# A change to a kernel

A Trainium2 kernel in raw Bass. Each change is traced through the code before it is run; then its result is given, and at the end why.

## The inputs

From the reference program:

~~~python
kernel_name = 'mk_cond_seq_d4_seqx_r8_44e1ef'
~~~

The reference program's inputs, by name, type and shape:

~~~text
x: float32 [8, 256, 128]
cond_2048: float32 [8, 256]
mask_BxSx1_fk1: float32 [8, 256, 1]
mask_BxS_ik0: int32 [8, 256]
mask_BxS_ff1: float32 [8, 256]
L0_cond_ln_w: float32 [128]
L0_cond_ln_b: float32 [128]
L0_cond_Wq: float32 [128, 128]
L0_cond_bq: float32 [128]
L0_cond_Wk: float32 [128, 128]
L0_cond_bk: float32 [128]
L0_cond_Wv: float32 [128, 128]
L0_cond_bv: float32 [128]
L0_cond_W_emb: float32 [256, 256]
L0_cond_b_emb: float32 [256]
L0_cond_ln2_w: float32 [128]
L0_cond_ln2_b: float32 [128]
L0_cond_W_out: float32 [128, 128]
L0_cond_b_out: float32 [128]
L1_cond_norm_scale: float32 [128]
L1_cond_norm_bias: float32 [128]
L1_cond_Wq: float32 [128, 128]
L1_cond_bq: float32 [128]
L1_cond_Wk: float32 [128, 128]
L1_cond_bk: float32 [128]
L1_cond_Wv: float32 [128, 128]
L1_cond_bv: float32 [128]
L1_cond_film_emb_W: float32 [256, 256]
L1_cond_film_emb_b: float32 [256]
L1_cond_film_norm_scale: float32 [128]
L1_cond_film_norm_bias: float32 [128]
L1_cond_film_out_W: float32 [128, 128]
L1_cond_film_out_b: float32 [128]
L2_cond_ln_g: float32 [128]
L2_cond_ln_b: float32 [128]
L2_cond_ada_w: float32 [384, 256]
L2_cond_ada_b: float32 [384]
L2_cond_in_proj_w: float32 [512, 128]
L2_cond_conv_w: float32 [256, 4]
L2_cond_conv_b: float32 [256]
L2_cond_x_proj_w: float32 [96, 256]
L2_cond_dt_proj_w: float32 [256, 64]
L2_cond_dt_proj_b: float32 [256]
L2_cond_A_log: float32 [256, 16]
L2_cond_D_param: float32 [256]
L2_cond_out_proj_w: float32 [128, 256]
L3_cond_norm_w: float32 [128]
L3_cond_norm_b: float32 [128]
L3_cond_q_w: float32 [128, 128]
L3_cond_q_b: float32 [128]
L3_cond_k_w: float32 [128, 128]
L3_cond_k_b: float32 [128]
L3_cond_v_w: float32 [128, 128]
L3_cond_v_b: float32 [128]
L3_cond_emb_w: float32 [256, 256]
L3_cond_emb_b: float32 [256]
L3_cond_sb_norm_w: float32 [128]
L3_cond_sb_norm_b: float32 [128]
L3_cond_out_w: float32 [128, 128]
L3_cond_out_b: float32 [128]
~~~

## The kernel

This version passes the check below. Parts that the changes do not touch are left out, as marked.

~~~python
import concourse.bass as bass
from concourse import mybir
from contextlib import ExitStack
B, T, D, TE = 8, 256, 128, 256
N = B * T
HALVES = 2
NH = N // HALVES
BH = B // HALVES
TILES = NH // 128
BANK = 512
DI, NS, RANK, TAPS = 256, 16, 64, 4
CH = DI // 128
HEADS = (8, 16, 16)
# ... lines 14 to 24 left out
    at, out = 0, {}
# ... lines 26 to 29 left out
def cond_seq_kernel(nc, a_x, a_cond, a_w0, a_w1, a_w2, a_dtp, a_convt, a_cols, a_rows, a_keep0, a_mask1, a_keep3,
# ... lines 31 to 34 left out
    with ctx:
        def sb(name, shape, dt=f32, on=ctx):
            return on.enter_context(nc.sbuf_tensor(name, shape, dt))
        def ps(name, shape, dt=f32, on=ctx):
            return on.enter_context(nc.psum_tensor(name, shape, dt))
        def sem(name, on=ctx):
            return on.enter_context(nc.semaphore(name))
# ... lines 42 to 66 left out
        ones = sb("ones", [3, 128], bf16)
# ... lines 68 to 77 left out
        semb = sb("semb", [D, 2 * B])
        with ExitStack() as on:
            s_cols, s_w0, s_w1, s_w2, s_x = (sem(n, on) for n in ("s_cols", "s_w0", "s_w1", "s_w2", "s_x"))
            s_m = sem("s_m", on)
            s_cst, s_pool, s_dve = sem("s_cst", on), sem("s_pool", on), sem("s_dve", on)
            s_ce, s_semb, s_fold, s_folded = (sem(n, on) for n in ("s_ce", "s_semb", "s_fold", "s_folded"))
            s_keepT = sem("s_keepT", on)
# ... lines 85 to 92 left out
            s_mpart, s_bpart, s_rows = sem("s_mpart", on), sem("s_bpart", on), sem("s_rows", on)
# ... lines 94 to 101 left out
            def _(sp):
                sp.dma_start(cols[:, :], a_cols).then_inc(s_cols, 16)
                sp.dma_start(cond[:, :], a_cond).then_inc(s_cols, 16)
                sp.dma_start(rows[:, :], a_rows).then_inc(s_cols, 16)
                sp.dma_start(w0[:, :], a_w0).then_inc(s_w0, 16)
                sp.dma_start(xT[:, :], a_x).then_inc(s_x, 16)
                sp.dma_start(w1[:, :], a_w1).then_inc(s_w1, 16)
                sp.dma_start(w2[:, :], a_w2).then_inc(s_w2, 16)
                sp.dma_start(dtp[:, :], a_dtp).then_inc(s_w2, 16)
                sp.wait_ge(s_mpart, 1)
# ... lines 112 to 115 left out
                for i in range(3):
                    sp.wait_ge(s_bpart, i + 1)
                    for j in range(3):
                        sp.dma_start(brow[i][j:j + 1, :], bpart[j][:, i * 3 * D:(i + 1) * 3 * D]).then_inc(s_rows, 16)
                sp.wait_ge(s_rows, 16 * 18)
                sp.wait_ge(s_x, 16)
                sp.wait_ge(s_w2, 32)
            @block.gpsimd
            def _(pool):
# ... lines 125 to 129 left out
                pool.memset(ones[:, :], 1.0).then_inc(s_cst, 1)
# ... lines 131 to 211 left out
            def _(pe):
# ... lines 213 to 220 left out
                for name, w, i in layers:
# ... lines 222 to 226 left out
                    for part in range(2):
                        for c in range(2):
                            last = pe.matmul(Pemb[i][:, part * B:(part + 1) * B],
                                             mat("emb" + name, c, 256)[:, part * 128:(part + 1) * 128],
                                             semb[:, c * B:(c + 1) * B], start=(c == 0), stop=(c == 1))
                    if i == 2:
                        for part, src in ((0, 1), (1, 0), (2, 2)):
                            for c in range(2):
                                last = pe.matmul(Pemb[3][:, part * B:(part + 1) * B],
                                                 mat("ada", c, 384)[:, src * 128:(src + 1) * 128],
                                                 semb[:, c * B:(c + 1) * B], start=(c == 0), stop=(c == 1))
# ... lines 238 to 241 left out
        s_layer = {n: sem(f"l_{n}") for n in attention_steps}
        def attention_layer(i):
# ... lines 244 to 247 left out
            with ExitStack() as on:
# ... lines 249 to 257 left out
                qs, qT, vk = pair("qs", [128, NH]), pair("qT", [D, NH]), pair("vk", [128, NH])
# ... lines 259 to 263 left out
                def toks(h):
                    return slice(h * NH, (h + 1) * NH)
                block = on.enter_context(nc.Block())
                @block.tensor
                def _(pe):
# ... lines 269 to 291 left out
                    for h in two:
                        pe.wait_ge(s["ek"], BH * (before + h + 1))
# ... lines 294 to 309 left out
                    for h in two:
                        pe.wait_ge(s["vk"], before + h + 1)
# ... lines 312 to 337 left out
                def _(act):
# ... lines 339 to 368 left out
                    for h in two:
                        act.wait_ge(s["h"], BH * (before + h + 1))
# ... lines 371 to 373 left out
                def _(dve):
# ... lines 375 to 386 left out
                    for h in two:
# ... lines 388 to 391 left out
                        dve.tensor_tensor(qs[h][:, :].rearrange("p (g w) -> p g w", w=hw), qv,
                                          qmax[h][:, :].unsqueeze(2).to_broadcast([128, TILES * heads, hw]),
                                          ALU.subtract).then_inc(s["qs"], 1)
# ... lines 395 to 400 left out
                    for h in two:
                        dve.wait_ge(s["v"], before + h + 1)
                        dve.tensor_tensor(vk[h][:, :].rearrange("p (t d) -> p t d", d=D),
                                          Pa[h][:, :].rearrange("p (t d) -> p t d", d=D),
                                          keep[i][:, h * TILES:(h + 1) * TILES].unsqueeze(2).to_broadcast([128, TILES, D]),
                                          ALU.mult).then_inc(s["vk"], 1)
                        dve.wait_ge(s["ek"], BH * (before + h + 1))
# ... lines 408 to 421 left out
                    for h in two:
# ... lines 423 to 429 left out
                        else:
                            dve.tensor_copy(attc[h][:, :], Pa[h][:, BANK:BANK + BH * D]).then_inc(s["attcr"], 1)
# ... lines 432 to 467 left out
        def mamba_projections(u, zs, dt, dtu, bc, sel, acoef, dskip):
            with ExitStack() as on:
# ... lines 470 to 472 left out
                s = {n: sem(f"m_{n}", on) for n in names}
# ... lines 474 to 489 left out
                def toks(h):
                    return slice(h * NH, (h + 1) * NH)
# ... lines 492 to 495 left out
                def _(sp):
                    sp.dma_start(wb[:, :], a_convt.to_broadcast([D, TAPS * DI])).then_inc(s["wb"], 16)
                    sp.wait_ge(s["wb"], 16)
                @block.gpsimd
                def _(pool):
# ... lines 501 to 524 left out
                    for h in two:
                        for c in range(CH):
                            k = h * CH + c + 1
                            pool.wait_ge(s["lab"], k)
                            pool.wait_ge(s["mx"], k)
                            pool.tensor_tensor(dt[c][:, toks(h)], dt[c][:, toks(h)], dtu[c][:, toks(h)], ALU.add).then_inc(s["dt"], 1)
                            pool.wait_ge(s["dt"], k)
                            pool.tensor_tensor(dtu[c][:, toks(h)], dt[c][:, toks(h)], u[c][:, toks(h)], ALU.mult).then_inc(s["dtu"], 1)
                            pool.wait_ge(s["dtu"], k)
                            pool.memset(dt[c][:, toks(h)].rearrange("p (b t) -> p b t", t=T)[:, :, 0:1], 1e37).then_inc(s["dtA"], 1)
                @block.tensor
                def _(pe):
# ... lines 537 to 540 left out
                    for h in two:
                        wide(Pa[h], center[:, :], xT[:, toks(h)]).then_inc(s["mean"], 1)
# ... lines 543 to 547 left out
                    for h in two:
                        pe.wait_ge(s["xn"], BH * (h + 1))
# ... lines 550 to 586 left out
                def _(act):
# ... lines 588 to 597 left out
                    for h in two:
                        for c in range(CH):
                            act.wait_ge(s["u"], h * CH + c + 1)
                            act.activation(u[c][:, toks(h)], P[h][c][:, :], ACT.Tanh, bias=cbh[:, c:c + 1]).then_inc(s["tu"], 1)
                    for h in two:
                        for c in range(CH):
                            act.wait_ge(s["zp"], h * CH + c + 1)
                            act.activation(zs[c][:, toks(h)], P[h][c][:, :], ACT.Tanh).then_inc(s["tz"], 1)
# ... lines 606 to 609 left out
                    for h in two:
                        for c in range(CH):
                            k = h * CH + c + 1
                            act.wait_ge(s["dtp"], k)
                            act.activation(dt[c][:, toks(h)], P[h][c][:, :], ACT.Abs, bias=col(f"dtb_{c}")).then_inc(s["ab"], 1)
                            act.wait_ge(s["ab"], k)
                            act.activation(dt[c][:, toks(h)], dt[c][:, toks(h)], ACT.Exp, scale=-1.0).then_inc(s["eab"], 1)
                            act.wait_ge(s["eab"], k)
                            act.activation(dt[c][:, toks(h)], dt[c][:, toks(h)], ACT.Ln, bias=one[:, :]).then_inc(s["lab"], 1)
                @block.vector
                def _(dve):
# ... lines 621 to 644 left out
                    for h in two:
                        k = h + 1
                        dve.wait_ge(s["bcp"], k)
                        dve.tensor_copy(bc[:, toks(h)], Pb[h][:, :]).then_inc(s["bc1"], 1)
                        dve.wait_ge(s["bc1"], k)
                        dve.tensor_tensor(tmp[h][64:128, :], Pb[h][64:128, :], bc[64:128, toks(h)], ALU.subtract).then_inc(s["r1"], 1)
                        dve.wait_ge(s["r1"], k)
                        dve.tensor_copy(bc[64:128, toks(h)], tmp[h][64:128, :]).then_inc(s["bc2"], 1)
                        dve.wait_ge(s["bc2"], k)
                        dve.tensor_tensor(tmp[h][96:128, :], tmp[h][96:128, :], bc[96:128, toks(h)], ALU.subtract).then_inc(s["r2"], 1)
                        dve.wait_ge(s["r2"], k)
                        dve.tensor_copy(bc[96:128, toks(h)], tmp[h][96:128, :]).then_inc(s["bc3"], 1)
                    for h in two:
                        for c in range(CH):
                            dve.wait_ge(s["ab"], h * CH + c + 1)
                            dve.tensor_scalar(dtu[c][:, toks(h)], P[h][c][:, :], col(f"dtb_{c}"), 0.0, ALU.add,
                                              ALU.max).then_inc(s["mx"], 1)
        def mamba_scan(u, zs, dt, dtu, bc, sel, acoef, dskip):
            with ExitStack() as on:
                (s_b, s_c, s_dA, s_bu, s_h, s_ccopy, s_hc, s_y, s_ym, s_skip, s_o, s_x) = (
                    sem(f"v_{n}", on) for n in "b c dA bu h ccopy hc y ym skip o x".split())
# ... lines 666 to 673 left out
                def toks(h):
                    return slice(h * NH, (h + 1) * NH)
# ... lines 676 to 730 left out
                def _(act):
                    def decay(n, at, parity, first, *_):
                        for c in range(CH):
                            if not first:
                                act.wait_ge(s_h, (at - 2) * CH + c + 1)
                            act.activation(dA[parity][c][:, :], dt[c][:, toks(half[0])], ACT.Exp,
                                           scale=acoef[:, bass.ds(n + c * NS, 1)]).then_inc(s_dA, 1)
                        act.wait_ge(s_c, at + 1)
                        if not first:
# ... lines 740 to 746 left out
                def _(dve):
                    def scan(n, at, parity, first, *_):
                        dve.wait_ge(s_b, at + 1)
                        for c in range(CH):
                            if not first:
                                dve.wait_ge(s_h, (at - 2) * CH + c + 1)
                            dve.tensor_tensor(bu[parity][c][:, :], dtu[c][:, toks(half[0])], Pbb[:, :], ALU.mult).then_inc(s_bu, 1)
                        for c in range(CH):
                            dve.wait_ge(s_dA, at * CH + c + 1)
                            dve.wait_ge(s_bu, at * CH + c + 1)
                            if not first:
# ... lines 758 to 761 left out
                    for h in two:
                        half[0] = h
                        steps(dve, h, scan)
                        for c in range(CH):
                            dve.wait_ge(s_y, ((h + 1) * NS - 1) * CH + c + 1)
                            dve.tensor_tensor(ym[c][:, toks(h)], Py[c][:, :], zs[c][:, toks(h)], ALU.mult).then_inc(s_ym, 1)
                    for h in two:
                        dve.wait_ge(s_o, h + 1)
                        for b in range(BH):
                            xb = xT[:, (h * BH + b) * T:(h * BH + b + 1) * T]
                            dve.scalar_tensor_tensor(xb, (Pbb, Pcb)[h][:, b * T:(b + 1) * T],
                                                     gate[:, h * BH + b:h * BH + b + 1], xb, ALU.mult, ALU.add).then_inc(s_x, 1)
                @block.gpsimd
                def _(pool):
                    def times_c(n, at, parity, first, *_):
                        pool.wait_ge(s_ccopy, at + 1)
                        for c in range(CH):
                            pool.wait_ge(s_h, at * CH + c + 1)
                            if not first:
# ... lines 781 to 785 left out
        H3 = HEADS[2]
        W3 = D // H3
        QPARTS, KPARTS = (0, 0, 0, 1, 1, 2), (0, 1, 2, 0, 1, 0)
        MASK_AT, MAX_AT = 64, 96
        KMAX, KEXP = MASK_AT + 3, MAX_AT + 3
        VW = 32
        def softmax_layer():
# ... lines 793 to 818 stand in the diff
                    return slice(h * NH, (h + 1) * NH)
                block = on.enter_context(nc.Block())
                @block.sync
                def _(sp):
                    for h in two:
# ... lines 824 to 833 stand in the diff
                    for p in range(2):
                        for st in (qst[p], kst[p]):
                            pool.memset(st[:, :, :].bitcast(f32), 0.0).then_inc(s["zero"], 1)
                        pool.memset(vs[p][:, :, :, :], 0.0).then_inc(s["zero"], 1)
                    pool.wait_ge(s["zero"], 6)
                    at = 0
                    for p in range(2):
                        for rows_of_ones in (qst[p][MASK_AT:KMAX, :, :], kst[p][MAX_AT:KEXP, :, :], vs[p][:, :, :, W3:W3 + 1]):
                            if at:
                                pool.wait_ge(s["ones"], at)
                            pool.memset(rows_of_ones, 1.0).then_inc(s["ones"], 1)
                            at += 1
                @block.tensor
                def _(pe):
# ... lines 848 to 851 left out
                    for h in two:
                        wide(Pa[h], center[:, :], xT[:, toks(h)]).then_inc(s["mean"], 1)
# ... lines 854 to 861 left out
                    for h in two:
                        pe.wait_ge(s["r1"], h + 1)
                        for t in range(TILES):
                            pe.matmul(Pa[h][:, t * D:(t + 1) * D], z[h][:, t * 128:(t + 1) * 128], wqkv[2][:, 2 * D:3 * D],
                                      start=True, stop=False)
                            last = pe.matmul(Pa[h][:, t * D:(t + 1) * D], ones[:, :], brow[2][:, 2 * D:3 * D],
# ... lines 868 to 870 left out
                def _(act):
# ... lines 872 to 879 left out
                    qk = (("q", Pa, 0, "r1"), ("k", Pb, 1, "kr1"))
                    for h in two:
                        for n, P, bias, _ in qk:
                            act.wait_ge(s[n], h + 1)
                            act.activation(part[n][0][:, toks(h)], P[h][:, :], ACT.Identity,
                                           bias=bfold[2][:, bias:bias + 1]).then_inc(s[n + "1"], 1)
                        for n, _, _, r in qk:
                            act.wait_ge(s[r], h + 1)
                            act.activation(part[n][1][:, toks(h)], left[n][h][:, :], ACT.Copy).then_inc(s[n + "2"], 1)
                @block.vector
                def _(dve):
# ... lines 891 to 893 left out
                    for h in two:
                        for n, P, bias, r in (("q", Pa, 0, "r1"), ("k", Pb, 1, "kr1")):
                            dve.wait_ge(s[n + "1"], h + 1)
                            dve.scalar_tensor_tensor(left[n][h][:, :], P[h][:, :], bfold[2][:, bias:bias + 1],
                                                     part[n][0][:, toks(h)], ALU.add, ALU.subtract).then_inc(s[r], 1)
                        for n in "qk":
                            dve.wait_ge(s[n + "2"], h + 1)
                            dve.tensor_tensor(part[n][2][:, toks(h)], left[n][h][:, :], part[n][1][:, toks(h)],
                                              ALU.subtract).then_inc(s[n + "3"], 1)
                    for h in two:
                        dve.wait_ge(s["v"], h + 1)
# ... lines 905 to 913 stand in the diff
            with ExitStack() as on:
                s_ld = [[sem(f"t_ld{p}_{i}", on) for i in range(2)] for p in range(2)]
                (s_vs, s_s1, s_mx, s_s2, s_e, s_pv, s_ev, s_t1, s_rc, s_t1d, s_t2, s_t2d, s_nm, s_nmc, s_np, s_nz, s_neg) = (
                    sem(f"t_{n}", on) for n in "vs s1 mx s2 e pv ev t1 rc t1d t2 t2d nm nmc np nz neg".split())
                E = [sb(f"E{p}", [128, 4, 2, T], f32, on) for p in range(2)]
                yraw = [sb(f"yraw{p}", [128, 4, T], f32, on) for p in range(2)]
# ... lines 920 to 928 stand in the diff
                Pm = ps("Pm", [128, BANK], f32, on)
                def steps(eng, body):
                    body(0, 0, True, False)
                    body(1, 1, False, False)
                    with eng.Fori(2, B - 3, 2) as b:
                        for p in range(2):
                            body(b + p, p, False, False)
                    body(B - 2, 0, False, False)
                    body(B - 1, 1, False, True)
                block = on.enter_context(nc.Block())
                @block.sync
                def _(sp):
                    def load(b, p, i):
                        heads = slice(i * HALF, (i + 1) * HALF)
                        one = bass.ds(b, 1)
                        at = 0
                        for j, times in ((0, 3), (1, 2), (2, 1)):
                            src = q_parts[one, j, :, heads, :].rearrange("o c h t -> o c (h t)")
                            sp.dma_start(qst[p][at:at + times * W3, heads, :],
                                         src.to_broadcast([times, W3, HALF * T])).then_inc(s_ld[p][i], 16)
                            at += times * W3
                        at = 0
                        for times in (3, 2, 1):
                            src = k_parts[one, 0:times, :, heads, :].rearrange("o j c h t -> (o j c) (h t)")
                            sp.dma_start(kst[p][at:at + times * W3, heads, :], src).then_inc(s_ld[p][i], 16)
# ... lines 954 to 980 stand in the diff
                        pool.tensor_copy(vs[p][:, :, :, 0:W3], vc[:, bass.ds(b * 2, 2), :].rearrange(
                            "p t (h w) -> p t h w", w=W3)).then_inc(s_vs, 1)
                    for p in range(2):
                        copy_v(p, p)
                    with pool.Fori(2, B - 1, 2) as b:
                        for p in range(2):
                            pool.wait_ge(s_pv, (b + (p - 1)) * SETS)
                            copy_v(b + p, p)
                @block.tensor
                def _(pe):
                    def scores_for_max(at, h, p, wait):
                        if wait:
                            pe.wait_ge(s_mx, at * H3 + (h - 1))
                        for nt in range(2):
# ... lines 995 to 1007 stand in the diff
                        if st == 0:
                            pe.wait_ge(s_vs, b + 1)
                            if not first:
                                pe.wait_ge(s_ev, b * 2)
                        if st == SETS // 2:
                            pe.wait_ge(s_ev, b * 2 + 1)
                        for mt in range(2):
                            for g in range(4):
                                last = pe.matmul(PV[32 * g:32 * g + VW, st % 2, :], vs[p][:, mt, 4 * st + g, :],
                                                 E[st % 2][:, g, mt, :], start=(mt == 0), stop=(mt == 1))
                        last.then_inc(s_pv, 1)
                    def to_tokens(b, p, nt, last=False):
                        if nt == 0:
                            pe.wait_ge(s_ev, b * 2 + 2)
# ... lines 1022 to 1043 stand in the diff
                                h = 2 * j + i
# ... lines 1045 to 1081 stand in the diff
                        act.wait_ge(s_pv, b * SETS + (half + 1) * SETS // 2)
                        act.activation(yraw[p][:, 2 * half:2 * half + 2, :], PV[:, :, :], ACT.Copy).then_inc(s_ev, 1)
                    def body(b, p, first, last_of_all):
                        for j in range(PAIRS):
                            act.wait_ge(s_s2, b * PAIRS + (j + 1))
                            st = j // 2
                            if j % 2 == 0 and (st >= 2 or not first):
# ... lines 1089 to 1091 left out
                            if j == 0 and not first:
                                out_of_psum(b - 1, 1 - p, 1)
                            if j == 4:
                                out_of_psum(b, p, 0)
                    steps(act, body)
                    out_of_psum(B - 1, 1, 1)
                @block.vector
                def _(dve):
# ... lines 1100 to 1120 stand in the diff
                        dve.reciprocal(rec[p][:, nt, :], v[:, :, W3]).then_inc(s_rc, 1)
                        dve.wait_ge(s_rc, b * 2 + (nt + 1))
                        dve.tensor_tensor(ytok[p][:, nt, :].rearrange("p (h w) -> p h w", w=W3), v[:, :, 0:W3],
                                          rec[p][:, nt, :].unsqueeze(2).to_broadcast([128, H3, W3]), ALU.mult).then_inc(s_t1d, 1)
                    def features_out(b):
# ... lines 1126 to 1153 stand in the diff
                    features_out(B - 1)
        def softmax_output(yT):
            with ExitStack() as on:
                s = s_layer
                before = 2 * HALVES
                s_stored = sem("s_stored", on)
                two = range(HALVES)
                def pair(n, shape):
                    return [sb(f"o{n}_{h}", shape, f32, on) for h in two]
# ... lines 1163 to 1165 left out
                def toks(h):
                    return slice(h * NH, (h + 1) * NH)
                block = on.enter_context(nc.Block())
                @block.sync
                def _(sp):
                    for h in two:
                        sp.wait_ge(s["x"], before + h + 1)
                        sp.dma_start(out[:, toks(h)], xT[:, toks(h)]).then_inc(s_stored, 16)
                    sp.wait_ge(s_stored, 16 * HALVES)
                @block.tensor
                def _(pe):
# ... lines 1177 to 1180 left out
                    for h in two:
                        wide(Pa[h], center[:, :], yT[:, toks(h)]).then_inc(s["mean1"], 1)
# ... lines 1183 to 1189 left out
                def _(act):
# ... lines 1191 to 1198 left out
                    for h in two:
                        act.wait_ge(s["h"], BH * (before + h + 1))
                        act.activation(he[h][:, :], hb[h][:, :], ACT.Tanh).then_inc(s["he"], 1)
                @block.vector
                def _(dve):
# ... lines 1204 to 1209 left out
                    for h in two:
                        dve.wait_ge(s["o"], before + h + 1)
                        dve.scalar_tensor_tensor(xT[:, toks(h)], Pb[h][:, :], col("bout3"), xT[:, toks(h)],
                                                 ALU.add, ALU.add).then_inc(s["x"], 1)
                @block.gpsimd
                def _(pool):
                    for h in two:
                        pool.wait_ge(s["z2"], before + h + 1)
                        for b in range(BH):
                            g = h * BH + b
# ... lines 1220 to 1225 left out
def kernel(**inputs):
# ... lines 1227 to 1234 left out
             "3": ("L3_cond_", "q_w k_w v_w emb_w out_w norm_w norm_b q_b k_b v_b emb_b sb_norm_w sb_norm_b out_b")}
    keys = ["q", "k", "v", "emb", "out", "lnw", "lnb", "bq", "bk", "bv", "bemb", "ln2w", "ln2b", "bout"]
    m = {}
    def halves(w):
        return np.concatenate([w[i:i + 128] for i in range(0, w.shape[0], 128)], axis=1)
    for n, (prefix, parts) in names.items():
# ... lines 1241 to 1246 stand in the diff
    m["adat"], m["adas"], m["adag"] = a[p + "ada_b"].reshape(3, D)
    m["inp"] = a[p + "in_proj_w"].T
    xp = halves(a[p + "x_proj_w"].T).reshape(128, CH, RANK + 2 * NS)
    m["xdt"] = xp[:, :, :RANK].reshape(128, -1)
    m["xbc"] = xp[:, :, RANK:].reshape(128, -1)
    m["outp"] = halves(a[p + "out_proj_w"].T)
# ... lines 1253 to 1255 left out
    for c in range(CH):
        for key, part in (("convb", "conv_b"), ("dtb", "dt_proj_b"), ("dp", "D_param")):
            m[f"{key}_{c}"] = a[p + part][c * 128:(c + 1) * 128]
    arrays = {
        "a_x": a["x"].reshape(N, D).T,
# ... lines 1261 to 1265 left out
        "a_convt": a[p + "conv_w"].T.reshape(1, -1),
        "a_cols": np.stack([m[c] for c in COLS], axis=1),
        "a_rows": np.concatenate([m[r] for r in ROWS]).reshape(1, -1),
        "a_keep0": a["mask_BxSx1_fk1"].reshape(N // 128, 128),
        "a_mask1": a["mask_BxS_ik0"].reshape(N // 128, 128),
        "a_keep3": a["mask_BxS_ff1"].reshape(N // 128, 128),
# ... lines 1272 to 1274 left out
    for name in arrays:
        arrays[name] = np.ascontiguousarray(arrays[name])
        args.append(nc.dram_tensor(name, arrays[name].shape, mybir.dt.from_np(arrays[name].dtype),
                                   kind="ExternalInput").ap())
    args.append(nc.dram_tensor("out", (D, N), mybir.dt.float32, kind="ExternalOutput").ap())
    cond_seq_kernel(nc, *args)
    got = run_bass_kernel_spmd(nc, [arrays], core_ids=[0]).results[0]["out"]
    return np.ascontiguousarray(got.T).reshape(B, T, D)
~~~

## The check

Each version is built for the chip and then run in the instruction-level simulator with its race detector on. The run must end, and the outputs must be finite and agree with the reference within bounds. A version can fail by a data race, a semaphore race, a deadlock, NaN or inf, wrong values, a read of memory that it has not written, or a refusal by the build. The simulator fills memory that was never written with NaN and refuses most reads of bytes that still belong to an earlier tile.

## Change 1, to the kernel above

~~~diff
--- before.py
+++ after.py
@@ -793,26 +793,27 @@
             with ExitStack() as keep3:
                 q_parts = nc.dram_tensor("q_parts", (B, 3, W3, H3, T), bf16, kind="Internal").ap()
                 k_parts = nc.dram_tensor("k_parts", (B, 3, W3, H3, T), bf16, kind="Internal").ap()
+                s_written = [sem(f"s_written{h}", keep3) for h in range(HALVES)]
                 vc = sb("vc", [128, N // 128, D], f32, keep3)
                 vs = [sb(f"vs{p}", [128, 2, H3, VW], f32, keep3) for p in range(2)]
                 qst = [sb(f"qst{p}", [128, H3, T], bf16, keep3) for p in range(2)]
                 kst = [sb(f"kst{p}", [128, H3, T], bf16, keep3) for p in range(2)]
                 identb = sb("identb", [128, 128], bf16, keep3)
                 yT = sb("yT", [D, N], f32, keep3)
-                softmax_projections(q_parts, k_parts, vc, vs, qst, kst, identb)
-                softmax_attention(q_parts, k_parts, vc, vs, qst, kst, identb, yT)
+                part = {n: [sb(f"{n}part{j}", [D, N], bf16, keep3) for j in range(3)] for n in "qk"}
+                softmax_projections(q_parts, k_parts, vc, vs, qst, kst, identb, part, s_written)
+                softmax_attention(q_parts, k_parts, vc, vs, qst, kst, identb, yT, s_written)
                 softmax_output(yT)
-        def softmax_projections(q_parts, k_parts, vc, vs, qst, kst, identb):
+        def softmax_projections(q_parts, k_parts, vc, vs, qst, kst, identb, part, s_written):
             with ExitStack() as on:
                 names = ("mean", "sq", "var", "lnv", "rstd", "z", "q", "q1", "q2", "q3", "r1", "k", "k1", "k2", "k3", "kr1",
-                         "v", "vk", "w", "zero", "ones", "identb")
+                         "v", "vk", "zero", "ones", "identb")
                 s = {n: sem(f"a_{n}", on) for n in names}
                 two = range(HALVES)
                 def pair(n, shape, dt_=f32):
                     return [sb(f"a{n}_{h}", shape, dt_, on) for h in two]
                 tmp, rstd, z = pair("tmp", [D, NH]), pair("rstd", [D, NH]), pair("z", [D, NH])
                 left = {"q": pair("lq", [D, NH]), "k": pair("lk", [D, NH])}
-                part = {n: [sb(f"{n}part{j}", [D, N], bf16, on) for j in range(3)] for n in "qk"}
                 Pa = [ps(f"aPa_{h}", [128, NH], f32, on) for h in two]
                 Pb = [ps(f"aPb_{h}", [128, NH], f32, on) for h in two]
                 def toks(h):
@@ -824,10 +825,8 @@
                         for n, dst in (("q", q_parts), ("k", k_parts)):
                             for j in range(3):
                                 sp.wait_ge(s[f"{n}{j + 1}"], h + 1)
-                                for b in range(h * BH, (h + 1) * BH):
-                                    sp.dma_start(dst[b, j].rearrange("c h t -> h c t"),
-                                                 part[n][j][:, b * T:(b + 1) * T]).then_inc(s["w"], 16)
-                    sp.wait_ge(s["w"], 16 * 6 * B)
+                                sp.dma_start(dst[h * BH:(h + 1) * BH, j].rearrange("b c h t -> (c h) b t"),
+                                             part[n][j][:, toks(h)].rearrange("p (b t) -> p b t", t=T)).then_inc(s_written[h], 16)
                 @block.gpsimd
                 def _(pool):
                     pool.tensor_copy(identb[:, :], ident[:, :]).then_inc(s["identb"], 1)
@@ -905,9 +904,8 @@
                         dve.tensor_tensor(vc[:, h * TILES:(h + 1) * TILES, :], Pa[h][:, :].rearrange("p (t d) -> p t d", d=D),
                                           keep[2][:, h * TILES:(h + 1) * TILES].unsqueeze(2).to_broadcast([128, TILES, D]),
                                           ALU.mult).then_inc(s["vk"], 1)
-        def softmax_attention(q_parts, k_parts, vc, vs, qst, kst, identb, yT):
+        def softmax_attention(q_parts, k_parts, vc, vs, qst, kst, identb, yT, s_written):
             PAIRS = H3 // 2
-            AHEAD = (3, 3, 3, 3, 2, 2, 0, 0)
             HALF = H3 // 2
             LOADS = 16 * 7
             SETS = H3 // 4
@@ -920,9 +918,9 @@
                 ytok = [sb(f"ytok{p}", [128, 2, D], f32, on) for p in range(2)]
                 rec = [sb(f"rec{p}", [128, 2, H3], f32, on) for p in range(2)]
                 mx = sb("mx", [128, H3, 2], f32, on)
-                nleft = sb("nleft", [128, 2, H3], f32, on)
-                nm = sb("nm", [128, 2, 128 // H3, H3], bf16, on)
-                nmT = [sb(f"nmT{p}", [3 * H3, T], bf16, on) for p in range(2)]
+                nleft = sb("nleft", [128, 2, HALF], f32, on)
+                nm = sb("nm", [128, 2, 2, 128 // HALF, HALF], bf16, on)
+                nmT = [sb(f"nmT{i}", [3 * HALF, T], bf16, on) for i in range(2)]
                 S1 = [ps(f"S1_{i}", [128, 2, T], f32, on) for i in range(2)]
                 S2 = [ps(f"S2_{i}", [128, 2, 2, T], f32, on) for i in range(2)]
                 PV = ps("PV", [128, 2, T], f32, on)
@@ -954,27 +952,32 @@
                             at += times * W3
                         sp.dma_start(kst[p][MASK_AT:KMAX, heads, :], mrow[:, bass.ds(b * T + 2 * N, T)].unsqueeze(1).to_broadcast(
                             [3, HALF, T])).then_inc(s_ld[p][i], 16)
-                    def maxima_rows(b, p):
-                        sp.wait_ge(s_nmc, b + 1)
+                    def maxima_rows(b, p, i):
+                        sp.wait_ge(s_nmc, b * 2 + (i + 1))
                         for j in range(3):
-                            sp.dma_start(qst[p][MAX_AT + j:MAX_AT + j + 1, :, :],
-                                         nmT[p][j * H3:(j + 1) * H3, :]).then_inc(s_neg, 16)
+                            sp.dma_start(qst[p][MAX_AT + j:MAX_AT + j + 1, i * HALF:(i + 1) * HALF, :],
+                                         nmT[i][j * HALF:(j + 1) * HALF, :]).then_inc(s_neg, 16)
+                    sp.wait_ge(s_written[0], 16 * 6)
                     for p in range(2):
                         load(p, p, 0)
                         load(p, p, 1)
-                    maxima_rows(0, 0)
-                    with sp.Fori(2, B - 1, 2) as b:
+                    maxima_rows(0, 0, 0)
+                    sp.wait_ge(s_written[1], 16 * 6)
+                    with sp.Fori(0, B - 3, 2) as b:
                         for p in range(2):
-                            sp.wait_ge(s_s2, (b + p) * PAIRS - 3 * PAIRS // 2)
-                            load(b + p, p, 0)
-                            maxima_rows(b + (p - 1), 1 - p)
-                            sp.wait_ge(s_s2, (b + (p - 1)) * PAIRS)
-                            load(b + p, p, 1)
-                    maxima_rows(B - 1, 1)
+                            maxima_rows(b + p, p, 1)
+                            sp.wait_ge(s_s2, (b + p) * PAIRS + PAIRS // 2)
+                            load(b + (p + 2), p, 0)
+                            maxima_rows(b + (p + 1), 1 - p, 0)
+                            sp.wait_ge(s_s2, (b + p) * PAIRS + PAIRS)
+                            load(b + (p + 2), p, 1)
+                    maxima_rows(B - 2, 0, 1)
+                    maxima_rows(B - 1, 1, 0)
+                    maxima_rows(B - 1, 1, 1)
                     for p in range(2):
                         for i in range(2):
                             sp.wait_ge(s_ld[p][i], LOADS * B // 2)
-                    sp.wait_ge(s_neg, 3 * 16 * B)
+                    sp.wait_ge(s_neg, 3 * 16 * 2 * B)
                 @block.gpsimd
                 def _(pool):
                     def copy_v(b, p):
@@ -995,13 +998,13 @@
                             last = pe.matmul(S1[h % 2][:, nt, :], qst[p][0:KMAX, h, nt * 128:(nt + 1) * 128], kst[p][0:KMAX, h, :],
                                              start=True, stop=True)
                         last.then_inc(s_s1, 1)
-                    def maxima_to_rows(at, free, value):
-                        pe.wait_ge(s_np, (at + 1) * 4)
+                    def maxima_to_rows(at, i, free, value):
+                        pe.wait_ge(s_np, at * 8 + (i + 1) * 4)
                         if free is not None:
                             pe.wait_ge(free, value)
                         for nt in range(2):
                             last = pe.transpose(Pm[:, nt * 64:(nt + 1) * 64].bitcast(bf16),
-                                                nm[:, nt, :, :].rearrange("p a h -> p (a h)"), identb[:, :])
+                                                nm[:, i, nt, :, :].rearrange("p a h -> p (a h)"), identb[:, :])
                         last.then_inc(s_nm, 1)
                     def times_v(b, st, p, first):
                         pe.wait_ge(s_e, b * PAIRS + (2 * st + 2))
@@ -1022,22 +1025,23 @@
                             if last:
                                 pe.wait_ge(s_t2d, B - 1)
                             else:
-                                pe.wait_ge(s_nmc, b + 2)
+                                pe.wait_ge(s_nmc, b * 2 + 4)
                         else:
                             pe.wait_ge(s_t1d, b * 2 + 1)
                         for st in range(4):
                             turned = pe.transpose(Pm[:, st * 128:(st + 1) * 128], yraw[p][:, st, nt * 128:(nt + 1) * 128], ident[:, :])
                         turned.then_inc(s_t1, 1)
-                    def to_features(b, p):
+                    def to_features(b, p, last_of_all):
                         pe.wait_ge(s_t1d, b * 2 + 2)
+                        if not last_of_all:
+                            pe.wait_ge(s_nmc, b * 2 + 5)
                         for nt in range(2):
                             last = pe.transpose(Pm[:, nt * 128:(nt + 1) * 128], ytok[p][:, nt, :], ident[:, :])
                         last.then_inc(s_t2, 1)
                     def body(b, p, first, last_of_all):
-                        ahead = 0
                         for j in range(PAIRS):
-                            if j == 0:
-                                pe.wait_ge(s_neg, (b + 1) * 48)
+                            if j % (PAIRS // 2) == 0:
+                                pe.wait_ge(s_neg, (b * 2 + (1 + j // (PAIRS // 2))) * 48)
                             if j >= 2 or not first:
                                 pe.wait_ge(s_e, b * PAIRS + (j - 1))
                             for i in range(2):
@@ -1045,37 +1049,41 @@
                                 for mt in range(2):
                                     last = pe.matmul(S2[j % 2][:, i, mt, :], kst[p][0:KEXP, h, mt * 128:(mt + 1) * 128],
                                                      qst[p][0:KEXP, h, :], start=True, stop=True)
-                            last.then_inc(s_s2, 1)
-                            if not last_of_all:
-                                for h in range(ahead, ahead + AHEAD[j]):
+                                if i == 1:
+                                    last.then_inc(s_s2, 1)
+                                if not last_of_all:
                                     if h % HALF == 0:
                                         pe.wait_ge(s_ld[1 - p][h // HALF], (b + (2 + p)) * (LOADS // 2))
                                     scores_for_max(b + 1, h, 1 - p, True)
-                                ahead += AHEAD[j]
                             if j == 0:
                                 if not first:
                                     times_v(b - 1, SETS - 1, 1 - p, False)
+                                if isinstance(b, int) and b < 2:
+                                    maxima_to_rows(b, 1, s_nmc, b * 2 + 1)
+                                else:
+                                    maxima_to_rows(b, 1, s_t2d, b - 1)
                             elif j % 2 == 0:
                                 times_v(b, j // 2 - 1, p, first)
                             if not first and j in (2, 3):
                                 to_tokens(b - 1, 1 - p, j - 2)
-                            if not first and j == 5:
-                                to_features(b - 1, 1 - p)
-                            if not last_of_all and j == 7:
+                            if not last_of_all and j == 4:
                                 if first:
-                                    maxima_to_rows(b + 1, None, 0)
+                                    maxima_to_rows(b + 1, 0, s_nmc, 2)
                                 else:
-                                    maxima_to_rows(b + 1, s_t2d, b)
-                    for h in range(H3):
-                        if h % HALF == 0:
-                            pe.wait_ge(s_ld[0][h // HALF], LOADS)
-                        scores_for_max(0, h, 0, h >= 2)
-                    maxima_to_rows(0, None, 0)
+                                    maxima_to_rows(b + 1, 0, s_t1d, b * 2)
+                            if not first and j == 6:
+                                to_features(b - 1, 1 - p, last_of_all)
+                    for i in range(2):
+                        pe.wait_ge(s_ld[0][i], LOADS)
+                        for h in range(i * HALF, (i + 1) * HALF):
+                            scores_for_max(0, h, 0, h >= 2)
+                        if i == 0:
+                            maxima_to_rows(0, 0, None, 0)
                     steps(pe, body)
                     times_v(B - 1, SETS - 1, 1, False)
                     for nt in range(2):
                         to_tokens(B - 1, 1, nt, True)
-                    to_features(B - 1, 1)
+                    to_features(B - 1, 1, True)
                 @block.scalar
                 def _(act):
                     def out_of_psum(b, p, half):
@@ -1100,21 +1108,22 @@
                     def head_max(at, h):
                         dve.wait_ge(s_s1, at * H3 + (h + 1))
                         dve.tensor_reduce(mx[:, h, :], S1[h % 2][:, :, :], AX.X, ALU.max).then_inc(s_mx, 1)
-                    def maxima_parts(at):
-                        m = mx[:, :, :].rearrange("p h t -> p t h")
-                        dve.wait_ge(s_mx, (at + 1) * H3)
-                        dve.tensor_scalar(nm[:, :, 0, :], m, -1.0, None, ALU.mult).then_inc(s_np, 1)
-                        dve.wait_ge(s_np, at * 4 + 1)
-                        dve.scalar_tensor_tensor(nleft[:, :, :], m, -1.0, nm[:, :, 0, :], ALU.mult, ALU.subtract).then_inc(s_np, 1)
-                        dve.wait_ge(s_np, at * 4 + 2)
-                        dve.tensor_copy(nm[:, :, 1, :], nleft[:, :, :]).then_inc(s_np, 1)
-                        dve.wait_ge(s_np, at * 4 + 3)
-                        dve.tensor_tensor(nm[:, :, 2, :], nleft[:, :, :], nm[:, :, 1, :], ALU.subtract).then_inc(s_np, 1)
-                    def rows_out(at, p):
-                        dve.wait_ge(s_nm, at + 1)
-                        if not isinstance(at, int) or at >= 2:
-                            dve.wait_ge(s_neg, (at - 1) * 48)
-                        dve.tensor_copy(nmT[p][:, :], Pm[0:3 * H3, 0:128].bitcast(bf16)).then_inc(s_nmc, 1)
+                    def maxima_parts(at, i):
+                        m = mx[:, i * HALF:(i + 1) * HALF, :].rearrange("p h t -> p t h")
+                        before = at * 8 + i * 4
+                        dve.wait_ge(s_mx, at * H3 + (i + 1) * HALF)
+                        dve.tensor_scalar(nm[:, i, :, 0, :], m, -1.0, None, ALU.mult).then_inc(s_np, 1)
+                        dve.wait_ge(s_np, before + 1)
+                        dve.scalar_tensor_tensor(nleft[:, :, :], m, -1.0, nm[:, i, :, 0, :], ALU.mult, ALU.subtract).then_inc(s_np, 1)
+                        dve.wait_ge(s_np, before + 2)
+                        dve.tensor_copy(nm[:, i, :, 1, :], nleft[:, :, :]).then_inc(s_np, 1)
+                        dve.wait_ge(s_np, before + 3)
+                        dve.tensor_tensor(nm[:, i, :, 2, :], nleft[:, :, :], nm[:, i, :, 1, :], ALU.subtract).then_inc(s_np, 1)
+                    def rows_out(at, i, any_before=True):
+                        dve.wait_ge(s_nm, at * 2 + (i + 1))
+                        if any_before:
+                            dve.wait_ge(s_neg, at * 96 + i * 48)
+                        dve.tensor_copy(nmT[i][:, :], Pm[0:3 * HALF, 0:128].bitcast(bf16)).then_inc(s_nmc, 1)
                     def normalise(b, p, nt):
                         dve.wait_ge(s_t1, b * 2 + (nt + 1))
                         v = Pm[:, :].rearrange("p (h w) -> p h w", w=VW)
@@ -1126,28 +1135,30 @@
                         dve.wait_ge(s_t2, b + 1)
                         dve.tensor_copy(yT[:, bass.ds(b * T, T)], Pm[:, 0:T]).then_inc(s_t2d, 1)
                     def body(b, p, first, last_of_all):
-                        ahead = 0
                         for j in range(PAIRS):
                             if not last_of_all:
-                                if j == 0:
-                                    dve.wait_ge(s_np, (b + 1) * 4)
-                                for h in range(ahead, ahead + AHEAD[j]):
+                                if j % (PAIRS // 2) == 0:
+                                    dve.wait_ge(s_np, b * 8 + (1 + j // (PAIRS // 2)) * 4)
+                                for h in range(2 * j, 2 * j + 2):
                                     head_max(b + 1, h)
-                                ahead += AHEAD[j]
-                                if j == 5:
-                                    maxima_parts(b + 1)
+                                if j % (PAIRS // 2) == PAIRS // 2 - 1:
+                                    maxima_parts(b + 1, j // (PAIRS // 2))
+                            if j == 0:
+                                rows_out(b, 1, True)
                             if not first and j in (2, 3):
                                 normalise(b - 1, 1 - p, j - 2)
-                            if not first and j == 5:
+                            if not last_of_all and j == 4:
+                                rows_out(b + 1, 0)
+                            if not first and j == 6:
                                 features_out(b - 1)
-                            if not last_of_all and j == 7:
-                                rows_out(b + 1, 1 - p)
-                    dve.memset(nm[:, :, :, :], 0.0).then_inc(s_nz, 1)
-                    for h in range(H3):
-                        head_max(0, h)
+                    dve.memset(nm[:, :, :, :, :], 0.0).then_inc(s_nz, 1)
                     dve.wait_ge(s_nz, 1)
-                    maxima_parts(0)
-                    rows_out(0, 0)
+                    for i in range(2):
+                        for h in range(i * HALF, (i + 1) * HALF):
+                            head_max(0, h)
+                        maxima_parts(0, i)
+                        if i == 0:
+                            rows_out(0, 0, False)
                     steps(dve, body)
                     for nt in range(2):
                         normalise(B - 1, 1, nt)
@@ -1241,6 +1252,9 @@
         for key, part in zip(keys, parts.split()):
             m[key + n] = a[prefix + part]
         m["emb" + n] = halves(m["emb" + n])
+        if n == "3":
+            for key in ("q3", "k3", "bq3", "bk3"):
+                m[key] = m[key].reshape(-1, HEADS[2], D // HEADS[2]).swapaxes(1, 2).reshape(m[key].shape)
         m["embs" + n], m["embt" + n] = m["bemb" + n][:D], m["bemb" + n][D:]
     p = "L2_cond_"
     m["ada"] = halves(a[p + "ada_w"].T)
~~~

### Trace

1. The diff, hunk by hunk.
 - keep3: new `s_written[0..1]`; the six bf16 `part` tiles [128, 2048] move from the projection stack to `keep3`.
 - Projection stores: one DMA per (h, n, j), incrementing `s_written[h]`; `s["w"]` and its final wait go.
 - Attention buffers: `nleft` [128,2,8], `nm` [128,2,2,16,8], `nmT[i]` [24,256]; `AHEAD` goes.
 - SP: `maxima_rows` works per half, its loop is re-based to `Fori(0, B-3, 2)`, and two `s_written` waits appear.
 - PE: `maxima_to_rows`, `to_tokens` and `to_features` get new waits around bank `Pm`; S1 scores interleave with S2 per head; the `s_s2` increment moves.
 - DVE: `maxima_parts` and `rows_out` work per half.
 - Host: columns of q3, k3, bq3, bk3 are permuted.

2. Is the new store the same data? The destination `"b c h t -> (c h) b t"` has c stride 16·256 and h stride 256, so (c h) merges into 128 rows of stride 256. The shape is [128,4,256], and the source is [128,4,256]. Row c·16+h must hold head h, feature c. The host permutes `reshape(-1, 16, 8).swapaxes(1, 2)`, turning column h·8+c into c·16+h. This needs the weight as [in, out]. `m["emb"+n]` goes through `halves` untransposed, while `ada` uses `.T` first, and both are used alike as `mat(...)`, so these L-weights are [in, out] in `a`. The q lines of the packing are left out, but the same loop fills them. The bias is permuted alike, and v is not, which matches `vc` with `(h w)`.

3. Who orders the stores with the loads? Each `s_written[h]` gets 6 DMAs of 16, and the waits ask for `16 * 6`, the full count. The Trainium skill's DMA page says only the full count means landed. Batches 0 to 3 belong to half 0. Loads 0 and 1 follow the first wait; loads 2 to 7 follow the second. The DMA sources live in `keep3`, so no attention tile reuses their bytes while they are in flight. Closed.

4. Space: `part` adds 24 KiB to attention, whose own tiles (E 16, yraw 8, ytok 2, about 2 of small ones) come to about 52 KiB with it. The projection stage holds six `pair` tiles' worth 24, `left` 16 and `part` 24, or 64 KiB. Attention stays below that. In `softmax_output` the added 24 KiB meets pairs partly left out, so that total cannot be formed. PSUM is unchanged: S1 2, S2 4, PV 1, Pm 1 banks.

5. New operand shapes. `nm[:, i, nt, :, :]` flattens to 128 columns, and two transposes fill `Pm` words 0..127, seen as 256 bf16. `Pm[0:24, 0:128].bitcast(bf16)` is [24,256], equal to `nmT[i]`. Row a·8+h is part a, head h. The DMA sends rows j·8..j·8+7 to one partition's 8 heads, 2048 elements on both sides. The `nm` padding is zeroed and `dve.wait_ge(s_nz, 1)` precedes the parts. The memset has four free dimensions, contiguous.

6. Pm order on PE in body b: (b,1) rows at j=0, tokens of b-1 at j=2 and 3, (b+1,0) rows at j=4, features of b-1 at j=6. Each write must follow DVE's read of the previous content.
 - j=0: b=0 waits `s_nmc` 1 (rows_out(0,0)); b=1 waits 3 (rows_out(1,0), the last Pm user of body 0); b=2 waits `s_t2d` 1, from features_out(0) in body 1.
 - j=2: `b * 2 + 4` called with b-1 is 2b+2, which is rows_out(b,1).
 - j=3: `s_t1d` 2(b-1)+1, the first normalise.
 - j=4: `s_t1d` 2b, both normalises of b-1; in body 0, `s_nmc` 2.
 - j=6: `s_nmc` 2(b-1)+5 = 2b+3, rows_out(b+1,0). In body 7 nothing is written at j=4 and `s_t1d` 14 suffices.
 - Tail: tokens(7,0) waits `s_t2d` 7, from features_out(6).
 No PE write meets a DVE read in the bank.

7. Can a score overwrite S1 or mx too early? `scores_for_max(b+1, h)` waits `s_mx` 16(b+1)+h-1, the maximum of head h-2, the last reader of `S1[h % 2]`. In mx, `head_max(b+1, 0..7)` follows `s_np` 8b+4 and heads 8..15 follow 8b+8, after the parts of the same half. `nm[:, 0]` is rewritten at j=3 of body b, after rows_out(b,0) saw its transpose through `s_nm`; `nm[:, 1]` at j=7, after rows_out(b,1) at j=0. `nleft` is shared by the halves: half 1 writes it after waiting `before + 1` = 8·at+5, which needs half 0's fourth step finished.

8. Semaphore s_neg with DMAs in flight together? `rows_out` waits `at * 96 + i * 48`, all earlier groups landed, before it increments `s_nmc`; SP issues the next group only after that increment. So only one group of 48 is in flight, and PE's wait for (2b+1)·48 or (2b+2)·48 is exact. The same wait protects `nmT[i]`. Total: 16 groups, 768, equal to `3 * 16 * 2 * B`.

9. SP trips. B=8 gives b=0,2,4, steps 0 to 5. Step q issues (q,1), load(q+2, half 0), (q+1,0), load(q+2, half 1). After the loop (6,1), (7,0), (7,1). Loads cover 2..7. Half 0 heads 0..7 are last read by S2 of j=3 in body q, counted by `s_s2` 8q+4; half 1 by 8q+8. The S1 reads of batch q happened in body q-1. The increment sits on the `i == 1` matmul's last `mt`, so it covers both heads. The `s_ld` counts: body 0 asks 2·56=112 on parity 1; body 1 asks 4·56=224 on parity 0, loads 0 and 2.

10. Maxima rows write `qst` partitions 96..98. S1 reads only `0:KMAX`, 67 rows. S2 of body b-2 used the same buffer, and `s_nm` comes from PE after those matmuls; the Trainium skill's TensorE page says matmuls complete in program order.

11. Is there a cycle? Body 0: PE j=0 needs `s_neg` 48 from (0,0), issued before SP waits on `s_written[1]`. PE scores (1,0),(1,1) need maxima of batch 0 only, finished in the preamble. DVE then takes both, and rows_out(0,1) needs PE's transpose, whose `s_np` 8 is done. SP sends (0,1), which PE j=4 needs. DVE j=3 forms parts (1,0); PE j=4 first needs `s_mx` 24 for head 9, which DVE's first `head_max` of j=4 gives before its rows_out. SP's (1,0) needs `s_nmc` 3; SP's next wait, `s_s2` 8, PE reaches with nothing further from SP once (0,1) is sent.
 Middle body 3: PE j=0 needs (3,0), sent in SP step 2, and load(4, half 0), also step 2 before it. `times_v(2,3)` needs only ACT's exponentials, and ACT's `out_of_psum(2,.,1)` follows its j=0 work. DVE waits at rows_out(3,1) until PE passes `times_v`, and nothing there needs DVE. Features at j=6 need `s_nmc` 9, given by DVE at j=4.
 Last body 7: rows_out(7,1) needs `s_neg` 720, 15 groups, sent after `s_nmc` 15 from body 6. PE's `s_t2d` 6 comes from features_out(5) in body 6. It ends.

12. Preamble: DVE rows_out(0,0,False) waits `s_nm` 1 while PE moves on to heads 8 and 9; head 9 needs `s_mx` 8+… = 8, met already only if h-1=8, which is so after head 7. No block.

13. Correction to step 12: for head 9 the count 8 means heads 0..7 are done, and that is enough because `S1[1]` was last read by head 7. Closed.

14. Weighing: every Pm handoff, s_neg group and buffer reuse has an exact count. Left unseen are the q/k packing lines and the output stage's tile sizes. The riskiest new access is the j=0 transpose of (b,1) into Pm, closed by `maxima_to_rows(b, 1, s_t2d, b - 1)` with the `s_nmc` case for b below 2. The forecast is a pass.

Verdict before the run: it passes the check (chance of passing: 86 in 100).

### Result

The version passed the check.

## Why change 1 passed

A near version failed with a semaphore race:

~~~text
SemaphoreRace: SP (I-2349) waits for semaphore $207 s_written >= 96, which can be met by SP (I-2171) (incremented it to 16), SP (I-2173) (incremented it to 32), SP (I-2175) (incremented it to 48), SP (I-2177) (incremented it to 64), SP (I-2179) (incremented it to 80), SP (I-2181) (incremented it to 96) and also by SP (I-2183) (incremented it to 112), SP (I-2185) (incremented it to 128), SP (I-2187) (incremented it to 144), SP (I-2189) (incremented it to 160), SP (I-2191) (incremented it to 176), SP (I-2193) (incremented it to 192): on hardware the wait may pass after either.
~~~

From that version to this one (the hunks that bear on the fault; one other is left out):

~~~diff
--- before.py
+++ after.py
@@ -794,5 +794,5 @@
                 q_parts = nc.dram_tensor("q_parts", (B, 3, W3, H3, T), bf16, kind="Internal").ap()
                 k_parts = nc.dram_tensor("k_parts", (B, 3, W3, H3, T), bf16, kind="Internal").ap()
-                s_written = sem("s_written", keep3)
+                s_written = [sem(f"s_written{h}", keep3) for h in range(HALVES)]
                 vc = sb("vc", [128, N // 128, D], f32, keep3)
                 vs = [sb(f"vs{p}", [128, 2, H3, VW], f32, keep3) for p in range(2)]
@@ -827,5 +827,5 @@
                                 sp.wait_ge(s[f"{n}{j + 1}"], h + 1)
                                 sp.dma_start(dst[h * BH:(h + 1) * BH, j].rearrange("b c h t -> (c h) b t"),
-                                             part[n][j][:, toks(h)].rearrange("p (b t) -> p b t", t=T)).then_inc(s_written, 16)
+                                             part[n][j][:, toks(h)].rearrange("p (b t) -> p b t", t=T)).then_inc(s_written[h], 16)
                 @block.gpsimd
                 def _(pool):
@@ -958,10 +958,10 @@
                             sp.dma_start(qst[p][MAX_AT + j:MAX_AT + j + 1, i * HALF:(i + 1) * HALF, :],
                                          nmT[i][j * HALF:(j + 1) * HALF, :]).then_inc(s_neg, 16)
-                    sp.wait_ge(s_written, 16 * 6)
+                    sp.wait_ge(s_written[0], 16 * 6)
                     for p in range(2):
                         load(p, p, 0)
                         load(p, p, 1)
                     maxima_rows(0, 0, 0)
-                    sp.wait_ge(s_written, 16 * 6 * HALVES)
+                    sp.wait_ge(s_written[1], 16 * 6)
                     with sp.Fori(0, B - 3, 2) as b:
                         for p in range(2):
@@ -1057,9 +1057,10 @@
                                     scores_for_max(b + 1, h, 1 - p, True)
                             if j == 0:
-                                if first:
-                                    maxima_to_rows(b, 1, s_nmc, 1)
+                                if not first:
+                                    times_v(b - 1, SETS - 1, 1 - p, False)
+                                if isinstance(b, int) and b < 2:
+                                    maxima_to_rows(b, 1, s_nmc, b * 2 + 1)
                                 else:
-                                    times_v(b - 1, SETS - 1, 1 - p, False)
-                                    maxima_to_rows(b, 1, *((s_t2d, b - 1) if b is not second else (s_nmc, 3)))
+                                    maxima_to_rows(b, 1, s_t2d, b - 1)
                             elif j % 2 == 0:
                                 times_v(b, j // 2 - 1, p, first)
~~~

The easiest place to break was the hand-over of `q_parts` and `k_parts` through DRAM. The projection stage no longer waits for its stores; SP waits later, half by half, while both halves' stores may be in flight. Half 0 issues 6 DMAs (q and k, three parts each) and half 1 another 6. With `s_written = [sem(f"s_written{h}", keep3) for h in range(HALVES)]`, `sp.wait_ge(s_written[0], 16 * 6)` can be met only by half 0's six full completions, so `load(0, ...)` and `load(1, ...)` read landed data; `s_written[1]` does the same before the loop loads batches 2 to 7.

The near version counted all 12 on one semaphore. Its message shows the wait for 96 open to the increments up to 96 and also to those up to 192: half 1's DMAs could fill the count while a half 0 store was still landing. The deciding rule is in the Trainium skill's DMA page: completion is not FIFO per issuing engine, and DMAs in flight that share a semaphore can pass a wait early. The message says the same of this wait.

The near version also chose `(s_nmc, 3)` by `b is not second`; its message does not mention this.

On a chip. No chip run of this version is shown, and a pass in the simulator leaves that open.

The trace in hindsight. The forecast was right. Step 3 decided it: six DMAs of 16 on each semaphore make 96 exact. It cites the full-count rule but leaves unsaid why two semaphores are needed, which the near version's message shows.

Step 12 is garbled, though its count of 8 and its "No block" hold: "head 9 needs `s_mx` 8+… = 8, met already only if h-1=8". For `at` 0 and h 9 the wait is h-1 = 8, met once heads 0 to 7 are reduced. Step 13 corrects it.

Step 11's "Middle body 3" says (3,0) was "sent in SP step 2, and load(4, half 0), also step 2 before it"; both hold. Its body 0 has a false clause: the `s_mx` 24 that PE needs for head 9 is not given by "DVE's first `head_max` of j=4", which raises the count to 25. The 24th increment is that of head 7, at DVE's j=3, so the wait is met earlier and no block follows.

Steps 2 and 4 rested on left-out packing lines and output tiles. The pass settles values, space and the absence of deadlock in the simulator.

To carry over. When a change lets a reader wait for only the first group of DMAs while a later group may be in flight, check that each group has its own semaphore, or that the later group's increments are ordered after the wait or after the first group's increments; without either, a partial count on a shared one does not identify which DMAs landed.
